# A change to a kernel

A Trainium2 kernel in raw Bass. Each change is traced through the code before it is run; then its result is given, and at the end why.

## The inputs

From the reference program:

~~~python
kernel_name = 'mk_xattn_ffn_d2_seqx_r8_96eee0'
~~~

The reference program's inputs, by name, type and shape:

~~~text
x: float32 [8, 256, 128]
ctx_1024: float32 [8, 256, 128]
itok_BxS_8_8191: int32 [8, 256]
itok_BxS2_1_8191: int32 [8, 256]
mask_BxSxS2_if1: int32 [8, 256, 256]
L0_xattn_wq_w: float32 [128, 128]
L0_xattn_wq_b: float32 [128]
L0_xattn_wk_w: float32 [128, 128]
L0_xattn_wk_b: float32 [128]
L0_xattn_wv_w: float32 [128, 128]
L0_xattn_wv_b: float32 [128]
L0_xattn_wo_w: float32 [128, 128]
L0_xattn_wo_b: float32 [128]
L0_ffn_Wg: float32 [128, 8]
L0_ffn_bg: float32 [8]
L0_ffn_W1: float32 [8, 128, 512]
L0_ffn_b1: float32 [8, 512]
L0_ffn_W2: float32 [8, 512, 128]
L0_ffn_b2: float32 [8, 128]
L1_xattn_W_q: float32 [128, 128]
L1_xattn_W_k: float32 [128, 128]
L1_xattn_W_v: float32 [128, 128]
L1_xattn_W_o: float32 [128, 128]
L1_ffn_W_fc: float32 [512, 128]
L1_ffn_W_proj: float32 [128, 512]
~~~

## The kernel

This version passes the check below. Parts that the changes do not touch are left out, as marked.

~~~python
from contextlib import ExitStack
import numpy as np
import concourse.bass as bass
from concourse import mybir
F32 = mybir.dt.float32
F16 = mybir.dt.float16
BF16 = mybir.dt.bfloat16
I32 = mybir.dt.int32
U32 = mybir.dt.uint32
ALU = mybir.AluOpType
ACT = mybir.ActivationFunctionType
AX = mybir.AxisListType
P = 128
B, S, D, H = 8, 256, 128, 16
DH = D // H
QT = S // P
NT = B * QT
HG = 4
NG = H // HG
NE, HID = 8, 512
# ... lines 21 to 25 left out
SLOT_TILES = NT + NE - 1
QK = 16.0
# ... lines 28 to 30 left out
XT_BUFS, X_BUFS, H_BUFS, HF_BUFS, Y_BUFS = 4, 3, 4, 3, 3
PARTS = 3
KB = 32
KS = KB // 4
KH = KB // 2
NPK = NG // 2
# ... lines 37 to 42 stand in the diff
        reset = np.float32(mem > np.float32(THRESHOLD))
        mem = np.float32(BETA) * mem + y - reset
        count += int(mem > np.float32(THRESHOLD))
    return count
def spike_levels():
    levels = []
    for count in range(1, STEPS + 1):
        low, high = np.float32(0.0), np.float32(2.0 * THRESHOLD)
        while np.nextafter(low, high) < high:
            middle = np.float32((np.float64(low) + np.float64(high)) / 2.0)
            low, high = (middle, high) if spikes_of(middle) < count else (low, middle)
        levels.append(float(low))
# ... lines 55 to 61 stand in the diff
        rows[r, 0] = MROW if r % 4 == 3 and r % KB // 4 < PARTS else 0.0
        rows[r, 1] = MROW if r < KB and PARTS <= r % KS < 2 * PARTS else 0.0
        rows[r, 2] = 1.0 if r % KH == DH else 0.0
    slopes = (2.0 ** (-8.0 / H)) ** np.arange(1, H + 1, dtype=np.float64)
    slope_col = np.stack([slopes[HG * g + i] for g in range(NG) for _ in range(B) for i in range(HG)]).astype(np.float32)[:, None]
    route = np.zeros((P, 4, P), np.float32)
    route[:, 0] = np.tile(np.arange(NE) - NE, NT)
    run = np.ones((NE, NT), np.float32)
# ... lines 70 to 78 stand in the diff
    names = ["norm_own", "xvar", "xrstd", "xn_ready", "xnT_done", "xnT_copied",
             "q_done", "q_copied", "k_done", "k_copied", "v_done", "v_copied", "q_hi", "q_lo",
             "k_hi", "k_lo", "k_rep", "q_tile", "p1_done", "max_done", "m_parts",
             "mT_done", "mT_copied", "m_rows", "p2_done", "exp_done", "pv_done", "o_copied", "ot_done",
             "ot_norm", "o_rc", "aT_done", "aT_copied", "op_done", "x_added"]
    if index == 1:
        names = [n for n in names if n not in ("k_done", "k_copied", "k_hi", "k_lo", "k_rep", "v_done")]
    ly = {n: sem(f"L{index}_{n}") for n in names}
    ly.update(index=index, bias=index == 0, position=index == 1)
# ... lines 88 to 91 left out
def build(nc, t, out):
    with ExitStack() as ctx:
        def sb(name, shape, dt=F32):
            return ctx.enter_context(nc.sbuf_tensor(name, shape, dt))
# ... lines 96 to 99 left out
        X = sb("X", [P, NT, D])
# ... lines 101 to 105 left out
        halves_in = sb("halves_in", [P, 3 * P], F16)
        weights_in = sb("weights_in", [P, 4 * P])
        spiking_in = sb("spiking_in", [P, 2 * HID])
        eye16 = sb("eye16", [P, P], F16)
        W = {("k", 0): first_in[:, 0:P], ("q", 0): first_in[:, P:2 * P],
# ... lines 111 to 125 left out
        q_hi = [sb(f"q_hi{i}", [P, S], F16) for i in range(2)]
        q_lo = [sb(f"q_lo{i}", [P, S], F16) for i in range(2)]
        k_hi, k_lo = sb("k_hi", [P, S], F16), sb("k_lo", [P, S], F16)
# ... lines 129 to 143 left out
        R = psum("R", [P, 2 * RING, QT, S])
        S1 = [R[:, i, :, :] for i in range(2)]
        S2 = [R[:, 2 + 2 * i:4 + 2 * i, :, :] for i in range(2)]
        M = [psum(f"M{i}", [P, 512]) for i in range(2)]
        M16 = [m[:, :].bitcast(F16) for m in M]
        pos_i = sb("pos_i", [P, S], I32)
# ... lines 150 to 152 left out
        pos_parts = sb("pos_parts", [P, KS, S], F16)
# ... lines 154 to 158 left out
        mask_any = sb("mask_any", [P, 1], I32)
# ... lines 160 to 173 left out
        bparts = sb("bparts", [P, PARTS, NE * D // P], F16)
        b2rows = sb("b2rows", [P, NE * D], F16)
        ones16 = sb("ones16", [P, P], F16)
        wg, bg = small_in[:, 4 * P:4 * P + NE], small_in[:, 4 * P + NE:4 * P + 2 * NE]
        xn2 = sb("xn2", [P, NT, D])
        before = halves_in[:, 0:2 * P].rearrange("p (a n) -> p a n", n=P)
        row16 = halves_in[:, 2 * P:3 * P]
        ones32 = sb("ones32", [P, P])
        route_c = small_in[:, 0:4 * P].rearrange("p (a n) -> p a n", n=P)
        top = sb("top", [P, NT])
        onehot = sb("onehot", [P, NT, NE], F16)
        t1 = sb("t1", [P, NT, NE])
        t2 = sb("t2", [P, NT, NE])
        first = sb("first", [P, NT])
        gate = sb("gate", [P, NT])
# ... lines 189 to 209 stand in the diff
        ys_dram = nc.dram_tensor("sorted_y", (SLOT_TILES * P, D), F32).ap()
        gT = [sb(f"gT{i}", [P, S]) for i in range(2)]
        st_all = sb("st_all", [P, NT, 6])
        mv_all = sb("mv_all", [P, NT, 2])
        ve_all = sb("ve_all", [P, NT])
        rstd_all = sb("rstd_all", [P, NT])
        xt = [xn2[:, HF_BUFS * HC + i, :] for i in range(XT_BUFS)]
        x_t = [sb(f"x_t{i}", [P, P]) for i in range(X_BUFS)]
        w1_t = [sb(f"w1_t{i}", [P, HC, P]) for i in range(X_BUFS)]
        hf = [xn2[:, i * HC:(i + 1) * HC, :].rearrange("p c d -> p (c d)") for i in range(HF_BUFS)]
# ... lines 220 to 226 stand in the diff
        moe["stored"] = [sem(f"moe_stored{i}") for i in range(Y_BUFS)]
        V_all = sb("V_all", [P, B, S])
        kv_f = [kf, xnT, qf]
        kv_rows = Pt[3][:, :, :].rearrange("p i n -> p (i n)").bitcast(F16).rearrange("p (j c s) -> p j c s", c=2, s=S)
        k_dram = nc.dram_tensor("k_rows", (B, P, NG, S), F16).ap()
        kv = {n: sem(f"kv_{n}") for n in ("done", "full", "high", "copied", "low", "stored")}
# ... lines 233 to 253 left out
        def row_bank(b, h):
            return R[:, (H * b + h) % RING, :, :]
        LAST_RING = (4, 5, 3, 1, 2)
        def key_bank(b, n):
            return R[:, LAST_RING[n % len(LAST_RING)] if b == B - 1 else RING + (H * b + n) % RING, :, :]
        def on_vector(ly, b):
            return b == B - 2 or b == B - 1 and ly["position"]
        def o_bank(b):
            return M[0] if b == B - 1 else M[1]
        def keep_running(pe, bank, n):
            for _ in range(n):
                pe.matmul(bank, ones16[:, :], ones16[:, :].unsqueeze(1).to_broadcast([P, 4, P]), start=True, stop=True)
        spare = R[:, 2 * RING - 1, :, :].rearrange("p q n -> p (q n)")
        FILLS = {(0, -1): (2, 1, 1, 1, 1, 2, 3, 3), (0, 0): (1, 1, 0, 1, 0, 0, 0, 0),
                 (1, -1): (3, 1, 1, 3, 3, 2, 3, 3), (1, 0): (1, 1, 1, 2, 2, 0, 0, 0)}
        def attention_on_tensor(pe, ly, masked, ffn=None):
            def rows_of(h):
                return slice(KB * (h % HG), KB * (h % HG) + KB)
            def p1(b, h, q):
                mm = pe.matmul(row_bank(b, h)[:, q, :], Qt[b % NBUF][rows_of(h), h // HG, q * P:(q + 1) * P],
                               Kt[b % NBUF][rows_of(h), h // HG, :], start=True, stop=not masked)
                if masked:
                    mm = pe.matmul(row_bank(b, h)[:, q, :], eye_bf[:, :], mask_bias[:, b * QT + q, :], start=False, stop=True)
                return mm
            def p2(b, pair, hh, k):
                h = 2 * (pair ^ 1) + hh
                mm = pe.matmul(key_bank(b, 2 * pair + hh)[:, k, :], Kt[b % NBUF][rows_of(h), h // HG, k * P:(k + 1) * P],
                               Qt[b % NBUF][rows_of(h), h // HG, :], start=True, stop=not masked)
                for q in range(QT if masked else 0):
                    mm = pe.matmul(key_bank(b, 2 * pair + hh)[:, k, q * P:(q + 1) * P],
# ... lines 284 to 318 left out
            def pv(b, par, g):
                pe.wait_ge(ly["exp_done"], H * b + HG * g + HG)
                tile, sub = g // 2, g % 2
                for k in range(QT):
                    for i in range(HG):
                        at = (k * NPK + tile) * 2 * (HG * KB + KH) + sub * HG * KB + i * KB
                        mm = pe.matmul(o_bank(b)[KB * i:KB * i + KB, tile * S:(tile + 1) * S], Vflat[par][:, at:at + KB],
                                       Pt[g][:, i, k * S:(k + 1) * S], start=(sub == 0 and k == 0),
                                       stop=(sub == 1 and k == QT - 1))
                mm.then_inc(ly["pv_done"], 1)
            def m_turn(b, par, half):
                pe.wait_ge(ly["m_parts"], 2 * b + half + 1)
                for q in range(QT):
                    mm = pe.transpose(M16[0][0:2 * KB, q * P:(q + 1) * P],
                                      mparts[par][:, half, q, :, :, :].rearrange("p i k g -> p (i k g)"), eye16[:, :])
                mm.then_inc(ly["mT_done"], 1)
            def slot_fn(b, par, s):
                new, nxt, cur, old, older = (exists(s, d) for d in (2, 1, 0, -1, -2))
                par1 = 1 - par
                if s == -1 and ly["bias"]:
                    pe.wait_ge(loaded_x, 16 * N_LOADS_X)
                    pe.wait_ge(inited, INIT_TILES)
                    pe.matmul(M[1][:, 0:D], vb[:, :], W["o", 0][:, :], start=True, stop=True).then_inc(ly["vb_turned"], 1)
# ... lines 342 to 368 left out
                if old:
# ... lines 370 to 372 left out
                    for n in range(QT * NPK):
                        q, tile = n // NPK, n % NPK
                        mm = pe.transpose(M[1][:, n * P:(n + 1) * P], Osb[par1][:, tile, q * P:(q + 1) * P], eye[:, :])
                    mm.then_inc(ly["ot_done"], 1)
# ... lines 377 to 380 left out
                if new:
# ... lines 382 to 388 left out
                    for q in range(QT):
                        mm = pe.transpose(M[0][:, q * P:(q + 1) * P], xn[par][:, q, :], eye[:, :])
                    mm.then_inc(ly["xnT_done"], 1)
# ... lines 392 to 407 left out
                if old:
                    pe.wait_ge(ly["ot_norm"], b)
                    for q in range(QT):
                        mm = pe.transpose(M[1][:, q * P:(q + 1) * P], attn[:, q, :], eye[:, :])
                    mm.then_inc(ly["aT_done"], 1)
# ... lines 413 to 424 left out
                if old:
                    pe.wait_ge(ly["aT_copied"], b)
                    for q in range(QT):
                        mm = pe.matmul(M[1][:, q * D:(q + 1) * D], aT[:, q * P:(q + 1) * P], W["o", ly["index"]][:, :],
                                       start=True, stop=True)
                    mm.then_inc(ly["op_done"], 1)
# ... lines 431 to 435 left out
                if nxt and ly["bias"]:
# ... lines 437 to 440 left out
                    for k in range(QT):
                        mm = pe.matmul(M[0][:, k * D:(k + 1) * D], ctxT[:, b + 1, k * P:(k + 1) * P],
                                       W["v", ly["index"]][:, :], start=True, stop=True)
                    mm.then_inc(ly["v_done"], 1)
# ... lines 445 to 478 left out
        def first_keys_on_tensor(pe, ly):
            pe.wait_ge(ctx_loaded, 16)
            pe.matmul(M[0][:, 0:S], W["k", 0][:, :], ctxT[:, 0, :], start=True, stop=True).then_inc(ly["k_done"], 1)
            keep_running(pe, spare, 2)
        KV_EARLY, KV_LAST = 3, B - 1
        KV_BANKS = (3, 5, 4, 3, 4, 5, 3, 4)
        def ahead_on_tensor(pe, start, end):
            for j in range(start, end):
# ... lines 487 to 490 left out
                for n in range(QT):
                    mm = pe.matmul(R[:, KV_BANKS[j], 1, n * D:(n + 1) * D], ctxT[:, j, n * P:(n + 1) * P], W["v", 1][:, :],
                                   start=True, stop=True)
                mm.then_inc(kv["done"], 1)
        def ahead_on_scalar(act, start, end):
            if start == 0:
                act.wait_ge(ly[0]["k_lo"], B)
                act.wait_ge(ly[0]["q_lo"], B)
            if start == KV_EARLY:
                act.wait_ge(kv["low"], KV_EARLY)
            for j in range(start, end):
                product = R[:, KV_BANKS[j], 0, :]
                act.wait_ge(kv["done"], j + 1)
                if j < KV_EARLY:
                    act.activation(kv_f[j][:, :], product, ACT.Copy, scale=QK).then_inc(kv["full"], 1)
                act.activation(kv_rows[:, j, 0, :], product, ACT.Copy, scale=QK).then_inc(kv["high"], 1)
                act.activation(V_all[:, j, :], R[:, KV_BANKS[j], 1, :], ACT.Copy).then_inc(kv["copied"], 1)
        def ahead_on_gpsimd(pool, start, end):
            for j in range(start, end):
                pool.wait_ge(kv["full"], j + 1)
                pool.wait_ge(kv["high"], j + 1)
                pool.tensor_tensor(kv_rows[:, j, 1, :], kv_f[j][:, :], kv_rows[:, j, 0, :], ALU.subtract).then_inc(kv["low"], 1)
        def ahead_on_vector(v, start, end):
            for j in range(start, end):
                v.wait_ge(kv["copied"], j + 1)
                v.scalar_tensor_tensor(kv_rows[:, j, 1, :], R[:, KV_BANKS[j], 0, :], QK, kv_rows[:, j, 0, :],
                                       ALU.mult, ALU.subtract).then_inc(kv["low"], 1)
# ... lines 518 to 546 left out
        def keys_on_scalar(act, ly, b, nxt):
# ... lines 548 to 550 left out
            act.activation(kf[:, :], M[0][:, 0:S], ACT.Identity, bias=qkbs[:, 1:2],
                           scale=QK).then_inc(ly["k_copied"], 1)
# ... lines 553 to 557 left out
        def attention_on_scalar(act, ly, ffn=None):
# ... lines 559 to 562 left out
            def slot_fn(b, par, s):
# ... lines 564 to 599 left out
                if new:
# ... lines 601 to 603 left out
                    scale, bias = QK / float(np.sqrt(DH)), qkbs[:, 0:1] if ly["bias"] else 0.0
# ... lines 605 to 693 left out
        def attention_on_vector(v, ly, ffn=None):
# ... lines 695 to 736 left out
            def slot_fn(b, par, s):
# ... lines 738 to 755 left out
                if s < 0:
# ... lines 757 to 765 left out
                    if s == -2 and ly["bias"]:
                        v.wait_ge(ly["q_hi"], 1)
                        v.wait_ge(ly["q_copied"], 1)
                        v.tensor_tensor(q_lo[par][:, :], qf[:, :], q_hi[par][:, :], ALU.subtract).then_inc(ly["q_lo"], 1)
# ... lines 770 to 779 left out
                    if s == -2 and ly["position"]:
                        v.wait_ge(ly["q_hi"], 1)
                        v.scalar_tensor_tensor(q_lo[par][:, :], M[0][:, 0:S], QK / float(np.sqrt(DH)), q_hi[par][:, :],
                                               ALU.mult, ALU.subtract).then_inc(ly["q_lo"], 1)
# ... lines 784 to 788 left out
                if s == -1 and ly["bias"]:
                    v.wait_ge(ly["vb_turned"], 1)
                    v.tensor_tensor(ob[:, :], ob[:, :], M[1][:, 0:D], ALU.add).then_inc(ly["ob_made"], 1)
# ... lines 792 to 810 left out
                if old:
# ... lines 812 to 815 left out
                    v.tensor_tensor(x, M[1][:, 0:S], x, ALU.add).then_inc(ly["x_added"], 1)
# ... lines 817 to 838 left out
        def key_rests_on_gpsimd(pool, ly, b, nxt):
# ... lines 840 to 845 left out
            pool.tensor_tensor(k_lo[:, :], kf[:, :], k_hi[:, :], ALU.subtract).then_inc(ly["k_lo"], 1)
        def attention_on_gpsimd(pool, ly):
            def part(b, par, half):
# ... lines 849 to 851 left out
                pool.tensor_scalar(mparts[par][:, half, :, :, 0, :].rearrange("p q i g -> p (q i) g"),
                                   nm[par][:, half, :, :, :].rearrange("p q i g -> p (q i) g"),
                                   1.0 / MROW, 0.0, ALU.mult, ALU.add).then_inc(ly["m_parts"], 1)
            def slot_fn(b, par, s):
# ... lines 856 to 876 left out
                if new:
# ... lines 878 to 882 left out
                    if s > -2:
                        pool.wait_ge(ly["q_hi"], b + 3)
                        pool.wait_ge(ly["q_copied"], b + 3)
                        pool.tensor_tensor(q_lo[par][:, :], qf[:, :], q_hi[par][:, :], ALU.subtract).then_inc(ly["q_lo"], 1)
# ... lines 887 to 890 left out
                if s >= 0 and nxt and ly["bias"]:
                    pool.wait_ge(ly["ob_made"], 1)
                    pool.tensor_tensor(X[:, (b + 1) * QT:(b + 2) * QT, :], X[:, (b + 1) * QT:(b + 2) * QT, :],
                                       ob[:, :].unsqueeze(1).to_broadcast([P, QT, D]), ALU.add).then_inc(ly["x_biased"], 1)
# ... lines 895 to 897 left out
                if s < 0 and nxt and ly["bias"]:
                    pool.wait_ge(ly["ob_made"], 1)
                    pool.tensor_tensor(X[:, (b + 1) * QT:(b + 2) * QT, :], X[:, (b + 1) * QT:(b + 2) * QT, :],
                                       ob[:, :].unsqueeze(1).to_broadcast([P, QT, D]), ALU.add).then_inc(ly["x_biased"], 1)
# ... lines 902 to 914 left out
        def load_weights(sp, n):
            sp.dma_start(w_ff[:, W_CHUNK * n:W_CHUNK * n + W_CHUNK, :], t["w"][:, W_CHUNK * n:W_CHUNK * n + W_CHUNK, :]) \
              .then_inc(moe["weights"], 16)
# ... lines 918 to 933 left out
        def attention_on_sync(sp, ly, late):
# ... lines 935 to 939 left out
            def slot_fn(b, par, s):
# ... lines 941 to 975 left out
                if s in late:
                    dst, src = late[s]
                    if s:
                        sp.wait_ge(loaded_late, 16 * sorted(late).index(s))
# ... lines 980 to 983 left out
        def gate_stats(v, n):
            tiles = range(GATE_PARTS[n] * QT, GATE_PARTS[n + 1] * QT)
            v.wait_ge(ly[0]["x_added"], GATE_PARTS[n + 1])
            for i in tiles:
                ii = v.bn_stats(st_all[:, i, :], X[:, i, :])
            ii.then_inc(moe["norm_own"], 1)
            v.wait_ge(moe["norm_own"], n + 1)
            for i in tiles:
                ii = v.bn_aggr(mv_all[:, i, :], st_all[:, i, :])
            ii.then_inc(moe["var"], 1)
        def gate_norms(v, start, end):
            for b in range(start, end):
                v.wait_ge(moe["rstd"], 2 * sum(b >= first for first in GATE_PARTS[1:]) + 2)
                for i in range(b * QT, b * QT + QT):
                    ii = v.tensor_scalar(xn2[:, i, :], X[:, i, :], mv_all[:, i, 0:1], rstd_all[:, i:i + 1],
                                         ALU.subtract, ALU.mult)
                ii.then_inc(moe["xn"], 1)
# ... lines 1001 to 1004 left out
        def gate_on_gpsimd(pool):
            for n in range(len(GATE_PARTS) - 1):
                ts = slice(GATE_PARTS[n] * QT, GATE_PARTS[n + 1] * QT)
                pool.wait_ge(moe["var"], n + 1)
                pool.tensor_scalar(ve_all[:, ts], mv_all[:, ts, 1], EPS, 0.0, ALU.add, ALU.add).then_inc(moe["rstd"], 1)
# ... lines 1010 to 1013 left out
        def gate_turn(pe, b):
# ... lines 1015 to 1020 left out
            for q in range(QT):
                mm = pe.transpose(gate_bank(b)[:, q, :], xn2[:, b * QT + q, :], eye[:, :])
            mm.then_inc(moe["xT"], 1)
        def gate_logits(pe, b):
            if b == 0:
                pe.wait_ge(loaded_late, 16 * N_LATE)
                pe.matmul(S1[0][:, 0, 0:NT * NE].rearrange("p (t e) -> p t e", e=NE), ones32[0:1, :],
                          bg[0:1, :].unsqueeze(1).to_broadcast([1, NT, NE]), start=True, stop=False)
            pe.wait_ge(moe["xTc"], b + 1)
            for i in range(b * QT, b * QT + QT):
                mm = pe.matmul(S1[0][:, 0, i * NE:(i + 1) * NE], gT[b % 2][:, i % QT * P:(i % QT + 1) * P], wg[:, :],
# ... lines 1032 to 1037 stand in the diff
            gate_logits(pe, B - 1)
            keep_running(pe, spare, 6)
            pe.wait_ge(moe["onehot"], 1)
            oh = onehot[:, :, :].rearrange("p t e -> p e t")
            by_expert = [m[:, 0:P].rearrange("p (e t) -> p e t", e=NE) for m in M]
# ... lines 1043 to 1054 stand in the diff
                if b >= 2:
                    act.wait_ge(moe["gm"], b - 1)
                act.activation(gT[b % 2][:, :].rearrange("p (q n) -> p q n", q=QT), gate_bank(b), ACT.Copy) \
# ... lines 1058 to 1075 stand in the diff
            num = route_c[:, 0, :].rearrange("p (t e) -> p t e", e=NE)
            step(v.tensor_reduce(top[:, :], logit[:, :, :], AX.X, ALU.max))
            step(v.tensor_tensor(t1[:, :, :], logit[:, :, :], top[:, :].unsqueeze(2).to_broadcast(te), ALU.is_equal))
            step(v.tensor_tensor(t2[:, :, :], t1[:, :, :], num, ALU.mult))
            step(v.tensor_reduce(first[:, :], t2[:, :, :], AX.X, ALU.min))
# ... lines 1081 to 1117 stand in the diff
            v.wait_ge(moe["exp"], 1)
            step(v.tensor_reduce(gsum[:, :], t2[:, :, :], AX.X, ALU.add))
            v.reciprocal(gate[:, :], gsum[:, :]).then_inc(moe["gate"], 1)
        def biases_on_gpsimd(pool):
            pool.wait_ge(loaded_late, 16 * 2)
            pool.memset(b2rows[:, :], 0.0).then_inc(moe["bsplit"], 1)
            pool.tensor_scalar(brest[:, :], braw[:, :], WS, 0.0, ALU.mult, ALU.add).then_inc(moe["bsplit"], 1)
            pool.wait_ge(moe["bsplit"], 2)
            pool.tensor_copy(bparts[:, 0, :], brest[:, :]).then_inc(parts_made, 1)
            pool.wait_ge(parts_made, 1)
            pool.tensor_tensor(brest[:, :], brest[:, :], bparts[:, 0, :], ALU.subtract).then_inc(parts_made, 1)
            pool.wait_ge(parts_made, 2)
            pool.tensor_copy(bparts[:, 1, :], brest[:, :]).then_inc(moe["bsplit"], 1)
            pool.wait_ge(moe["bsplit"], 3)
            pool.tensor_tensor(bparts[:, 2, :], brest[:, :], bparts[:, 1, :], ALU.subtract).then_inc(moe["bsplit"], 1)
        def positions_on_gpsimd(pool):
            pool.tensor_copy(pos_f[:, :], pos_i[:, :]).then_inc(parts_made, 1)
            pool.wait_ge(parts_made, 3)
            pool.tensor_scalar(pos_r[:, :], pos_f[:, :], slope[:, 0:1], SC / MROW, ALU.mult, ALU.mult).then_inc(parts_made, 1)
# ... lines 1137 to 1139 left out
            pool.tensor_tensor(pos_r[:, :], pos_r[:, :], pos_parts[:, PARTS, :], ALU.subtract).then_inc(parts_made, 1)
# ... lines 1141 to 1143 left out
            pool.tensor_tensor(pos_parts[:, PARTS + 2, :], pos_r[:, :], pos_parts[:, PARTS + 1, :], ALU.subtract).then_inc(parts_made, 1)
        def mask_raw(n):
            return Pt[n][:, :, :].rearrange("p i n -> p (i n)").bitcast(I32)
# ... lines 1147 to 1152 left out
        def mask_on_vector(v, i):
# ... lines 1154 to 1158 left out
            v.tensor_scalar(mask_bias[:, i, :], mask_raw(i // 8)[:, i % 8 * S:i % 8 * S + S], 0.0, MASKED,
                            ALU.is_equal, ALU.mult).then_inc(mk["bias"], 1)
# ... lines 1161 to 1169 left out
        def mask_on_tensor(pe):
            pe.wait_ge(mk["own"], NT + 2)
            pe.wait_ge(moe["hf"], SLOT_TILES)
            pe.matmul(S2[0][:, 0, 0, 0:1], ones32[:, :], mask_hit[:, :], start=True, stop=True).then_inc(mk["count"], 1)
        def inputs_on_gpsimd(pool, start, end):
            for j in range(start, end):
                if j >= XT_BUFS:
                    pool.wait_ge(moe["tT"], j - XT_BUFS + 1)
                pool.indirect_dma_start(xt[j % XT_BUFS], None, xn_dram,
                                        bass.IndirectOffsetOnAxis(ap=source[:, j:j + 1].bitcast(U32), axis=0)) \
                    .then_inc(moe["xt"][j % XT_BUFS], 16)
        def gather(pool, start, end):
            for i in range(start, end):
                pool.indirect_dma_start(yg[:, i, :], None, ys_dram,
# ... lines 1184 to 1192 stand in the diff
            pool.wait_ge(moe["source"], 1)
            pool.wait_ge(moe["xn_stored"], 16 * 2)
            inputs_on_gpsimd(pool, 0, XT_BUFS)
            for j in range(KV_EARLY):
                ahead_on_gpsimd(pool, j, j + 1)
                inputs_on_gpsimd(pool, XT_BUFS + j, XT_BUFS + j + 1)
            inputs_on_gpsimd(pool, XT_BUFS + KV_EARLY, SLOT_TILES)
            for j in range(2):
                values_on_gpsimd(pool, j)
            pool.wait_ge(moe["slots"], 1)
            for i in range(Y_BUFS):
                pool.wait_ge(moe["stored"][i], 16 * len(range(i, SLOT_TILES, Y_BUFS)))
            gather(pool, 0, 2 * QT)
        def is_tile(j):
            return 0 <= j < SLOT_TILES
        def tiles_loop(slot_fn):
            for s in range(-3, SLOT_TILES + 2):
                slot_fn(s)
        def normed_on_sync(sp, start, end):
            sp.wait_ge(moe["xn"], end)
            rows_out = xn_dram.rearrange("(i p) d -> p i d", p=P)
            sp.dma_start(rows_out[:, start * QT:end * QT, :], xn2[:, start * QT:end * QT, :]).then_inc(moe["xn_stored"], 16)
        def experts_on_sync(sp):
# ... lines 1216 to 1219 left out
            def slot_fn(s):
# ... lines 1221 to 1224 left out
                if 3 <= s < 3 + KV_EARLY:
# ... lines 1226 to 1230 left out
            for j in range(KV_EARLY, KV_LAST):
                ahead_high_on_sync(sp, j)
                ahead_low_on_sync(sp, j)
        def experts_on_tensor(pe):
            pe.wait_ge(moe["slots"], 2)
            pe.wait_ge(moe["weights"], 16 * B)
            pe.wait_ge(moe["brows"], 16 * PARTS)
            pe.wait_ge(kv["copied"], KV_EARLY)
# ... lines 1239 to 1246 left out
            def first(j):
# ... lines 1248 to 1251 left out
                for c in range(HC):
                    mm = pe.matmul(S2[j % H_BUFS // 2][:, j % 2, c // 2, (c % 2) * P:(c % 2 + 1) * P],
                                   w1_t[j % X_BUFS][:, c, :], x_t[j % X_BUFS][:, :], start=True, stop=True)
                mm.then_inc(moe["h"], 1)
            def turn(j):
# ... lines 1257 to 1259 left out
                pe.transpose(M[j % 2][:, 0:P], xt[j % XT_BUFS], eye[:, :]).then_inc(moe["tT"], 1)
            def second(j, e):
                pe.wait_ge(moe["hf"], j + 1)
                if j >= 2:
                    pe.wait_ge(moe["ysb"], j - 1)
                o = S1[j % 2][:, 0, 0:D]
                for c in range(HC):
# ... lines 1267 to 1273 stand in the diff
                        near[n] = e
                if s == -2:
                    first(0)
                elif s >= 0 and is_tile(s + 1):
                    first(s + 1)
# ... lines 1279 to 1283 left out
        def experts_on_scalar(act):
            act.wait_ge(moe["slots"], 2)
            for j in range(SLOT_TILES):
# ... lines 1287 to 1295 left out
        def experts_on_vector(v):
# ... lines 1297 to 1299 left out
            v.wait_ge(moe["slots"], 2)
            v.wait_ge(moe["weights"], 16 * B)
            def slot_fn(s):
                if is_tile(s + 3):
# ... lines 1304 to 1310 left out
                    v.tensor_copy(x_t[j % X_BUFS][:, :], M[j % 2][:, 0:P]).then_inc(moe["xc"], 1)
                if is_tile(s - 1):
# ... lines 1313 to 1316 left out
                    v.tensor_copy(ysb[j % Y_BUFS][:, :], S1[j % 2][:, 0, 0:D]).then_inc(moe["ysb"], 1)
# ... lines 1318 to 1322 left out
            ahead_on_vector(v, KV_EARLY, KV_EARLY + 2)
            add_experts(v, 0)
        def add_experts(v, b):
            v.wait_ge(moe[f"gathered{b}"], 16 * QT)
            for i in range(b * QT, b * QT + QT):
                ii = v.scalar_tensor_tensor(X[:, i, :], yg[:, i, :], gate[:, i:i + 1], X[:, i, :], ALU.mult, ALU.add)
            ii.then_inc(moe["x"], 1)
            v.wait_ge(moe["x"], b + 1)
        def mix_on_gpsimd(pool, b):
# ... lines 1332 to 1338 left out
            pool.tensor_tensor(X[:, b * QT:b * QT + QT, :], X[:, b * QT:b * QT + QT, :], ys, ALU.add).then_inc(moe["mixed"], 1)
# ... lines 1340 to 1345 left out
        def ffn_stats(v, n):
            tiles = range(FFN_PARTS[n] * QT, FFN_PARTS[n + 1] * QT)
            v.wait_ge(ly[1]["x_added"], FFN_PARTS[n + 1])
            for i in tiles:
                ii = v.bn_stats(st_all[:, i, :], X[:, i, :])
            ii.then_inc(ff["norm_own"], 1)
            v.wait_ge(ff["norm_own"], n + 1)
            for i in tiles:
                ii = v.bn_aggr(mv_all[:, i, :], st_all[:, i, :])
            ii.then_inc(ff["var"], 1)
        def ffn_bank(b, q):
            return S1[1][:, 0, 0:D] if b == B - 1 and q else M[b % 2][:, q * D:(q + 1) * D]
        def ffn_on_vector(v):
            levels = spike_levels()
            def spikes(b, par):
# ... lines 1361 to 1363 left out
                v.tensor_scalar(count[par][:, :], M[par][:, 0:S], levels[0], None, ALU.is_gt).then_inc(ff["level"], 1)
                for k in range(1, STEPS):
                    v.wait_ge(ff["level"], STEPS * b + k)
                    v.scalar_tensor_tensor(count[par][:, :], M[par][:, 0:S], levels[k], count[par][:, :],
                                           ALU.is_gt, ALU.add).then_inc(ff["level"], 1)
            def result(b, par):
# ... lines 1370 to 1372 left out
                v.scalar_tensor_tensor(fin[par][:, :, :].rearrange("p q d -> p (q d)"), count[par][:, :], 1.0 / STEPS,
                                       X[:, QT * b:QT * b + QT, :].rearrange("p q d -> p (q d)"),
                                       ALU.mult, ALU.add).then_inc(ff["out"], 1)
            def last_tile(q):
# ... lines 1377 to 1383 left out
                for k in range(1, STEPS):
                    v.wait_ge(ff["level"], done + k)
                    v.scalar_tensor_tensor(own, ffn_bank(b, q), levels[k], own, ALU.is_gt, ALU.add).then_inc(ff["level"], 1)
# ... lines 1387 to 1389 left out
                v.scalar_tensor_tensor(fin[par][:, q, :], own, 1.0 / STEPS, X[:, QT * b + q, :],
                                       ALU.mult, ALU.add).then_inc(ff["out"], 1)
# ... lines 1392 to 1399 left out
        def ffn_root(pool, n):
            ts = slice(FFN_PARTS[n] * QT, FFN_PARTS[n + 1] * QT)
            pool.wait_ge(ff["var"], n + 1)
            pool.tensor_scalar(ve_all[:, ts], mv_all[:, ts, 1], EPS, 0.0, ALU.add, ALU.add).then_inc(ff["rstd"], 1)
            pool.wait_ge(ff["rstd"], 2 * n + 1)
            pool.tensor_tensor(rstd_all[:, ts], ve_all[:, ts], mhalf[:, ts], ALU.pow).then_inc(ff["rstd"], 1)
        def ffn_on_gpsimd(pool):
            ffn_root(pool, 0)
            for b in range(B):
# ... lines 1409 to 1415 left out
                for i in range(b * QT, b * QT + QT):
                    ii = pool.tensor_scalar(xn[b % 2][:, i % QT, :], X[:, i, :], mv_all[:, i, 0:1], rstd_all[:, i:i + 1],
                                            ALU.subtract, ALU.mult)
                ii.then_inc(ff["xn"], 1)
        def ffn_on_tensor(pe):
            def slot_fn(b, par, s):
                if exists(s, 3):
# ... lines 1423 to 1425 left out
                    for q in range(QT):
                        mm = pe.transpose(S1[0][:, q, 0:P], xn[1 - par][:, q, :], eye[:, :])
                    mm.then_inc(ff["xT"], 1)
                if exists(s, 2):
# ... lines 1430 to 1432 left out
                    for c in range(HC):
                        mm = pe.matmul(S2[par][:, c // 2, c % 2, :], wfc[:, c * P:(c + 1) * P], gT[par][:, :],
                                       start=True, stop=True)
                    mm.then_inc(ff["h"], 1)
                if exists(s, 1):
# ... lines 1438 to 1444 left out
                    for q in range(QT):
                        for c in range(HC):
                            mm = pe.matmul(ffn_bank(b + 1, q), h2[1 - par][:, c, q * P:(q + 1) * P], wpr[:, c, :],
                                           start=(c == 0), stop=(c == HC - 1))
                        if q == QT - 1 or b + 1 == B - 1:
                            mm.then_inc(ff["y"], 1)
            return slot_fn
        def ffn_on_scalar(act):
            def slot_fn(b, par, s):
# ... lines 1454 to 1464 left out
                if exists(s, 2):
# ... lines 1466 to 1468 left out
                    act.activation(h2[par].rearrange("p c n -> p (c n)"), flat, ACT.Square).then_inc(ff["sq"], 1)
# ... lines 1470 to 1482 left out
        def _(sp):
# ... lines 1484 to 1488 left out
            late = {0: (pos_i[:, :], t["pos"]), 1: (small_in[:, :], t["small"]), 2: (halves_in[:, :], t["halves"]),
# ... lines 1490 to 1498 left out
            sp.wait_ge(moe["bsplit"], 4)
            for c in range(PARTS):
                sp.dma_start(b2rows[c:c + 1, :], bparts[:, c, :]).then_inc(moe["brows"], 16)
# ... lines 1502 to 1534 left out
        def _(v):
            v.memset(mhalf[:, :], -0.5).then_inc(inited, 1)
            v.memset(ones32[:, :], 1.0).then_inc(inited, 1)
# ... lines 1538 to 1576 left out
def kernel(**inputs):
# ... lines 1578 to 1591 left out
    weights = {}
# ... lines 1593 to 1615 left out
~~~

## The check

Each version is built for the chip and then run in the instruction-level simulator with its race detector on. The run must end, and the outputs must be finite and agree with the reference within bounds. A version can fail by a data race, a semaphore race, a deadlock, NaN or inf, wrong values, a read of memory that it has not written, or a refusal by the build. The simulator fills memory that was never written with NaN and refuses most reads of bytes that still belong to an earlier tile.

## Change 1, to the kernel above

~~~diff
--- before.py
+++ after.py
@@ -37,6 +37,8 @@
 NBUF = 3
 RING = 3
 MASKED = -1e30
+ROUNDING = 1.5 * P * 2 ** 23
+ROWS_ON_VECTOR = 10
 def spikes_of(y):
     y, mem, count = np.float32(y), np.float32(0.0), 0
     for _ in range(STEPS):
@@ -55,7 +57,8 @@
     return levels
 def constants():
     eye = np.eye(P, dtype=np.float32)
-    before = np.stack([np.triu(np.ones((P, P), np.float16), 1), np.ones((P, P), np.float16)], axis=1)
+    before = np.stack([np.triu(np.ones((P, P), np.float16), 1) - np.ones((P, P), np.float16),
+                       np.ones((P, P), np.float16)], axis=1)
     rows = np.zeros((P, 4), np.float32)
     rows[:, 3] = 1.0 / MROW
     for r in range(P):
@@ -70,9 +73,10 @@
     run[:, 0] = 0.0
     route[:, 1] = run.reshape(-1)
     route[:, 2] = np.arange(P)
-    row16 = np.tile(np.arange(P, dtype=np.float16), (P, 1))
+    row16 = np.tile(-np.arange(P, dtype=np.float16), (P, 1))
     route[:, 3, 0:NT] = np.arange(NT) * P + np.arange(P)[:, None]
     route[:, 3, NT:NT + SLOT_TILES] = np.arange(SLOT_TILES) * P
+    route[:, 3, NT + SLOT_TILES:NT + 2 * SLOT_TILES] = np.arange(SLOT_TILES) * P + ROUNDING
     return {"c_eye": eye, "c_before": before, "c_rows": rows, "c_slope": slope_col,
             "c_route": route, "c_row16": row16}
 def layer(index, sem):
@@ -189,21 +193,20 @@
         gsum = sb("gsum", [P, NT])
         cum = sb("cum", [P, NE, NT])
         rbase = sb("rbase", [P, NE, NT])
-        cnt_i = sb("cnt_i", [P, NE], I32)
-        cnt_s = sb("cnt_s", [P, NE], I32)
         ntile = sb("ntile", [P, NE])
-        tend = sb("tend", [P, NE])
-        tstart = sb("tstart", [P, NE])
+        bounds = sb("bounds", [P, NE + 1])
+        tstart, tend = bounds[:, 0:NE], bounds[:, 1:NE + 1]
+        back = sb("back", [P, NE])
         slotf = sb("slotf", [P, NT])
         slot = sb("slot", [P, NT], I32)
         cmp = sb("cmp", [P, SLOT_TILES, NE])
         expf = sb("expf", [P, SLOT_TILES])
         expert = sb("expert", [P, SLOT_TILES], I32)
-        within = sb("within", [P, NT])
+        minus_within = sb("minus_within", [P, NT])
         tile_of = sb("tile_of", [P, NT])
-        within_i = sb("within_i", [P, NT], I32)
-        is_tile_of = sb("is_tile_of", [P, NT, SLOT_TILES])
-        token_at = sb("token_at", [P, NT, SLOT_TILES], F16)
+        is_tile_of = sb("is_tile_of", [P, NT, SLOT_TILES], F16)
+        token_at = sb("token_at", [P, NT - ROWS_ON_VECTOR, SLOT_TILES], F16)
+        row_gap = sb("row_gap", [P, NT - ROWS_ON_VECTOR, P], F16)
         is_row = sb("is_row", [P, NT, P], F16)
         source = sb("source", [P, SLOT_TILES], I32)
         xn_dram = nc.dram_tensor("normed_x", (NT * P, D), F32).ap()
@@ -220,7 +223,7 @@
         ysb = [sb(f"ysb{i}", [P, D]) for i in range(Y_BUFS)]
         yg = w_ff[:, 0:NT, :]
         moe = {n: sem(f"moe_{n}") for n in (
-            "weights", "bsplit", "brows", "xn_stored", "rows_known", "tiles_marked", "tokens_known", "sourced", "source",
+            "weights", "bsplit", "brows", "xn_stored", "rows_known", "tiles_marked", "tokens_known", "tiles_of", "row_gaps", "rows_marked", "sourced", "source",
             "norm_own", "var", "rstd", "xn", "xT", "xTc", "gm",
             "r", "exp", "gate", "onehot", "ranks", "slots", "tT", "xc", "w1", "h", "hf", "y", "ysb", "gathered0", "gathered1", "gathered2", "gathered3", "gathered", "x", "scaled", "mixed")}
         moe["xt"] = [sem(f"moe_xt{i}") for i in range(XT_BUFS)]
@@ -1032,6 +1035,7 @@
                                start=False, stop=i == NT - 1)
             mm.then_inc(moe["gm"], 1)
         def gate_on_tensor(pe):
+            free_bank = R[:, 2, :, :].rearrange("p q n -> p (q n)")
             gate_logits(pe, B - 2)
             keep_running(pe, spare, 5)
             gate_turn(pe, B - 1)
@@ -1043,12 +1047,19 @@
             pe.matmul(by_expert[1], before[:, 1, :], oh, start=True, stop=True).then_inc(moe["ranks"], 1)
             pe.matmul(by_expert[0], before[:, 0, :], oh, start=True, stop=True).then_inc(moe["ranks"], 1)
             ahead_on_tensor(pe, 0, KV_EARLY)
+            keep_running(pe, free_bank, 4)
+            pe.wait_ge(moe["tiles_marked"], 1)
+            for i in range(ROWS_ON_VECTOR):
+                if i % 5 == 0:
+                    pe.wait_ge(moe["rows_known"], i // 5 + 1)
+                pe.matmul(S1[1][:, 0, 0:SLOT_TILES], is_row[:, i, :], is_tile_of[:, i, :], start=(i == 0), stop=False)
             pe.wait_ge(moe["tokens_known"], 1)
-            for i in range(NT):
-                if i % 4 == 0:
-                    pe.wait_ge(moe["rows_known"], i // 4 + 1)
-                mm = pe.matmul(S1[1][:, 0, 0:SLOT_TILES], is_row[:, i, :], token_at[:, i, :], start=(i == 0), stop=(i == NT - 1))
+            pe.wait_ge(moe["rows_marked"], 1)
+            for i in range(ROWS_ON_VECTOR, NT):
+                mm = pe.matmul(S1[1][:, 0, 0:SLOT_TILES], is_row[:, i, :], token_at[:, i - ROWS_ON_VECTOR, :],
+                               start=False, stop=(i == NT - 1))
             mm.then_inc(moe["sourced"], 1)
+            keep_running(pe, free_bank, 14)
         def gate_copies(act, start, end):
             for b in range(start, end):
                 act.wait_ge(moe["xT"], b + 1)
@@ -1058,18 +1069,32 @@
                    .then_inc(moe["xTc"], 1)
         def gate_on_scalar(act):
             gate_copies(act, GATE_AHEAD, B)
-            act.wait_ge(moe["r"], 5)
+            act.wait_ge(moe["r"], 7)
             act.activation(t2[:, :, :].rearrange("p t e -> p (t e)"), t1[:, :, :].rearrange("p t e -> p (t e)"),
                            ACT.Exp).then_inc(moe["exp"], 1)
             act.wait_ge(warmed, 1)
             act.activation(table_warm[:, :], mhalf[:, 0:1], ACT.Silu).then_inc(warmed, 1)
-            ahead_on_scalar(act, 0, KV_EARLY)
+            ahead_on_scalar(act, 0, 1)
+            rows_on_scalar(act)
+            ahead_on_scalar(act, 1, KV_EARLY)
+        def rows_on_scalar(act):
+            act.wait_ge(moe["tiles_of"], 2)
+            for i in range(ROWS_ON_VECTOR, NT):
+                ii = act.activation(row_gap[:, i - ROWS_ON_VECTOR, :], row16[:, :], ACT.Square,
+                                    bias=minus_within[:, i:i + 1], scale=-1.0)
+            ii.then_inc(moe["row_gaps"], 1)
+            act.wait_ge(moe["row_gaps"], 1)
+            act.activation(is_row[:, ROWS_ON_VECTOR:NT, :].rearrange("p i n -> p (i n)"),
+                           row_gap[:, :, :].rearrange("p i n -> p (i n)"), ACT.Relu, bias=1.0, scale=-1.0) \
+               .then_inc(moe["rows_marked"], 1)
         def route_on_vector(v):
             count = [0]
             def step(ins):
                 ins.then_inc(moe["r"], 1)
                 count[0] += 1
                 v.wait_ge(moe["r"], count[0])
+            step(v.memset(tstart[:, 0:1], 0.0))
+            step(v.memset(back[:, :], -ROUNDING))
             v.wait_ge(moe["gm"], B)
             logit = S1[0][:, 0, 0:NT * NE].rearrange("p (t e) -> p t e", e=NE)
             te = [P, NT, NE]
@@ -1081,37 +1106,34 @@
             v.tensor_tensor(onehot[:, :, :], num, first[:, :].unsqueeze(2).to_broadcast(te), ALU.is_equal).then_inc(moe["onehot"], 1)
             step(v.tensor_tensor(t1[:, :, :], logit[:, :, :], top[:, :].unsqueeze(2).to_broadcast(te), ALU.subtract))
             v.wait_ge(moe["ranks"], 1)
-            tot = M[1][:, 0:P].rearrange("p (e t) -> p e t", e=NE)
             step(v.tensor_tensor_scan(cum[:, :, :].rearrange("p e t -> p (e t)"), route_c[:, 1, :], M[1][:, 0:P],
                                       0.0, ALU.mult, ALU.add))
-            step(v.tensor_scalar(cnt_i[:, :], cum[:, :, NT - 1], float(P - 1), None, ALU.add))
-            step(v.tensor_scalar(cnt_s[:, :], cnt_i[:, :], -P, None, ALU.bitwise_and))
-            step(v.tensor_copy(ntile[:, :], cnt_s[:, :]))
-            step(v.tensor_tensor_scan(tend[:, :], ones32[:, 0:NE], ntile[:, :], 0.0, ALU.mult, ALU.add))
-            step(v.tensor_tensor(tstart[:, :], tend[:, :], ntile[:, :], ALU.subtract))
-            step(v.tensor_tensor(rbase[:, :, :], cum[:, :, :], tot, ALU.subtract))
-            step(v.tensor_tensor(rbase[:, :, :], rbase[:, :, :], tstart[:, :].unsqueeze(2).to_broadcast([P, NE, NT]), ALU.add))
+            step(v.tensor_scalar(ntile[:, :], cum[:, :, NT - 1], (P - 1) / 2, ROUNDING, ALU.add, ALU.add))
+            step(v.tensor_tensor_scan(tend, back[:, :], ntile[:, :], 0.0, ALU.add, ALU.add))
+            step(v.tensor_tensor(rbase[:, :, :], cum[:, :, :], tstart.unsqueeze(2).to_broadcast([P, NE, NT]), ALU.add))
             v.wait_ge(moe["ranks"], 2)
             step(v.tensor_tensor(cum[:, :, :], M[0][:, 0:P].rearrange("p (e t) -> p e t", e=NE), rbase[:, :, :], ALU.add))
             step(v.tensor_tensor(cum[:, :, :], cum[:, :, :], onehot[:, :, :].rearrange("p t e -> p e t"), ALU.mult))
             step(v.tensor_reduce(slotf[:, :], cum[:, :, :].rearrange("p e t -> p t e"), AX.X, ALU.add))
-            v.tensor_copy(slot[:, :], slotf[:, :]).then_inc(moe["slots"], 1)
-            v.wait_ge(moe["slots"], 1)
-            step(v.tensor_scalar(within_i[:, :], slot[:, :], P - 1, None, ALU.bitwise_and))
-            step(v.tensor_copy(within[:, :], within_i[:, :]))
-            step(v.tensor_tensor(tile_of[:, :], slotf[:, :], within[:, :], ALU.subtract))
+            v.tensor_scalar(tile_of[:, :], slotf[:, :], -(P - 1) / 2, ROUNDING, ALU.add, ALU.add).then_inc(moe["tiles_of"], 1)
+            v.wait_ge(moe["tiles_of"], 1)
+            v.scalar_tensor_tensor(minus_within[:, :], tile_of[:, :], -ROUNDING, slotf[:, :], ALU.add, ALU.subtract) \
+                .then_inc(moe["tiles_of"], 1)
             ij = [P, NT, SLOT_TILES]
             v.tensor_tensor(is_tile_of[:, :, :], tile_of[:, :].unsqueeze(2).to_broadcast(ij),
-                            route_c[:, 3, NT:NT + SLOT_TILES].unsqueeze(1).to_broadcast(ij), ALU.is_equal) \
+                            route_c[:, 3, NT + SLOT_TILES:NT + 2 * SLOT_TILES].unsqueeze(1).to_broadcast(ij), ALU.is_equal) \
                 .then_inc(moe["tiles_marked"], 1)
-            for i in range(NT):
-                ii = v.tensor_scalar(is_row[:, i, :], row16[:, :], within[:, i:i + 1], None, ALU.is_equal)
-                if i % 4 == 3:
+            v.wait_ge(moe["tiles_of"], 2)
+            for i in range(ROWS_ON_VECTOR):
+                ii = v.tensor_scalar(is_row[:, i, :], row16[:, :], minus_within[:, i:i + 1], route_c[:, 3, i:i + 1],
+                                     ALU.is_equal, ALU.mult)
+                if i % 5 == 4:
                     ii.then_inc(moe["rows_known"], 1)
             v.wait_ge(moe["sourced"], 1)
             v.tensor_copy(source[:, :], S1[1][:, 0, 0:SLOT_TILES]).then_inc(moe["source"], 1)
+            v.tensor_copy(slot[:, :], slotf[:, :]).then_inc(moe["slots"], 1)
             je = [P, SLOT_TILES, NE]
-            step(v.tensor_tensor(cmp[:, :, :], tend[:, :].unsqueeze(1).to_broadcast(je),
+            step(v.tensor_tensor(cmp[:, :, :], tend.unsqueeze(1).to_broadcast(je),
                                  route_c[:, 3, NT:NT + SLOT_TILES].unsqueeze(2).to_broadcast(je), ALU.is_le))
             step(v.tensor_reduce(expf[:, :], cmp[:, :, :], AX.X, ALU.add))
             v.tensor_scalar(expert[:, :], expf[:, :], float(NE - 1), None, ALU.min).then_inc(moe["slots"], 1)
@@ -1184,9 +1206,10 @@
                                         bass.IndirectOffsetOnAxis(ap=slot[:, i:i + 1].bitcast(U32), axis=0)) \
                     .then_inc(moe[f"gathered{i // QT}" if i < MIX * QT else "gathered"], 16)
         def tokens_on_gpsimd(pool):
-            ij = [P, NT, SLOT_TILES]
+            late = NT - ROWS_ON_VECTOR
             pool.wait_ge(moe["tiles_marked"], 1)
-            pool.tensor_tensor(token_at[:, :, :], is_tile_of[:, :, :], route_c[:, 3, 0:NT].unsqueeze(2).to_broadcast(ij),
+            pool.tensor_tensor(token_at[:, :, :], is_tile_of[:, ROWS_ON_VECTOR:NT, :],
+                               route_c[:, 3, ROWS_ON_VECTOR:NT].unsqueeze(2).to_broadcast([P, late, SLOT_TILES]),
                                ALU.mult).then_inc(moe["tokens_known"], 1)
         def gather_on_gpsimd(pool):
             tokens_on_gpsimd(pool)
@@ -1267,7 +1290,6 @@
                     pe.matmul(o, hf[j % HF_BUFS][:, c * P:(c + 1) * P], second_weights(e, c), start=(c == 0), stop=False)
                 pe.matmul(o, ones16[:, :], b2rows[:, bass.ds(e * D, D)], start=False, stop=True).then_inc(moe["y"], 1)
             near = {}
-            keep_running(pe, spare, 8)
             def slot_fn(s):
                 if s >= 1 and (s - 1) % 4 == 0 and is_tile(s - 1):
                     for n, e in enumerate(experts_of(s - 1, min(4, SLOT_TILES - s + 1))):
~~~

### Trace

1. The hunks, in order.
 - Constants: `ROUNDING = 1.5 * P * 2 ** 23` (1.5·2^30) and `ROWS_ON_VECTOR = 10`.
 - `before[:, 0]` becomes strict upper triangle minus ones; `row16` is negated; `route[:, 3]` gains columns 39 to 61.
 - Buffers: `cnt_i`, `cnt_s`, `within_i` go; `bounds` [P, 9] holds `tstart` and `tend`; `back`, `minus_within`, `row_gap` are new; `is_tile_of` becomes F16; `token_at` shrinks to 6 tiles.
 - Semaphores `tiles_of`, `row_gaps`, `rows_marked` are added.
 - `gate_on_tensor`: fills on `R[:, 2]`, and the source matmuls split 10 and 6.
 - `gate_on_scalar`: `r` threshold 5 to 7, and `rows_on_scalar` between KV products 0 and 1.
 - `route_on_vector`: two memsets, rounding arithmetic, a later `slot` copy.
 - `tokens_on_gpsimd`: only tiles 10 to 15.
 - `experts_on_tensor`: `keep_running(pe, spare, 8)` removed.

2. Does the rounding give tile counts? fp32 spacing between 2^30 and 2^31 is 2^7 = 128, and ROUNDING is a multiple of it. `ntile` is cum + 63.5 + ROUNDING. Count 0 gives 63.5, rounded to 0. Count 1 gives 64.5, rounded to 128. Count 128 gives 191.5, rounded to 128; 129 gives 192.5, rounded to 256. An integer plus 63.5 never hits a tie at 64 mod 128. This is the old ceiling, plus ROUNDING.

3. The scan `tensor_tensor_scan(tend, back[:, :], ntile[:, :], 0.0, ALU.add, ALU.add)` forms (back + state) + ntile. First trip: −ROUNDING + 0 + (ROUNDING + n0) = n0. Later states are multiples of 128 up to 2944, so state − ROUNDING has magnitude within the binade with spacing 128 and is exact. `tend` is `bounds[:, 1:9]`, so `tstart[:, e]` reads the previous end, and `tstart[:, 0:1]` is the memset zero. All nine columns are written before `rbase` reads them; each `step` waits on its own increment.

4. Is the rank still exclusive? `cum` is the running total including the current tile. The old code subtracted `tot`. The new `before[:, 0]` subtracts ones, so M[0] holds (earlier tokens in the tile) − (total of the tile). Sum: cum + tstart + earlier − total, the same number. −1 and 0 are exact in F16. The `tot` read of M[1] disappears, and M[0] is still read after `v.wait_ge(moe["ranks"], 2)`.

5. `tile_of` = slotf − 63.5 + ROUNDING. With slotf = 128a + w, w = 0 gives −63.5 and w = 127 gives +63.5; both round to 128a. `minus_within` = (tile_of − ROUNDING) − slotf = −w. Columns 39 to 61 of `route[:, 3]` hold 128a + ROUNDING, exact in fp32, and 61 is below 128. The slice `NT + SLOT_TILES:NT + 2 * SLOT_TILES` is 39:62, so equality marks the right tile.

6. Row marks on VectorE: `row16` is −r, compared with −w, then multiplied by `route_c[:, 3, i:i + 1]`. The −0.0 at r = 0 equals 0. For i = 9 the largest token is 1279, exact in F16. Both pointer scalars are fp32, which the Trainium skill's Vector engine page requires to match. `minus_within` is waited for with `v.wait_ge(moe["tiles_of"], 2)`, so no stale scalar read arises.

7. Row marks on ScalarE: scale −1 and bias −w give (r − w)², at most 127² = 16129, finite in F16, and at least 1 when r differs from w. Relu(1 − gap) is 1 or 0. `row_gap` is written by six ACTIVATEs, the last incrementing `row_gaps`; the Trainium skill's PSUM page calls the ScalarE queue strict FIFO, and the flat read follows `act.wait_ge(moe["row_gaps"], 1)`. Could `bias=1.0` be refused? The Trainium skill's ScalarE page allows immediate scale and bias; the printed code shows only 0.0 or pointers elsewhere, and how the builder materialises 1.0 is not shown. A small risk remains here.

8. Is `row16` loaded when ScalarE reads it? `gate_logits(pe, 0)` waits `loaded_late` at 16·N_LATE, its products lead to `gm`, VectorE waits `gm` at B, and ScalarE waits on `tiles_of`. The order is transitive.

9. The source matmuls. For i = 0 to 9: token-valued `is_row` times F16 `is_tile_of`. For i = 10 to 15: 0/1 `is_row` times `token_at[:, i - 10, :]`, indices 0 to 5. `tokens_on_gpsimd` multiplies tiles 10 to 15 by the matching tokens (2047 at most, exact). Only i = 0 has start and only i = 15 has stop. Empty slots sum to 0 as before. `rows_known` is incremented at i = 4 and 9 and waited for as 1 and 2 at i = 0 and 5. `tiles_marked`, `tokens_known` and `rows_marked` cover the other operands.

10. The `r` count: the memsets make 1 and 2, `top` 3, `t1` 4, `t2` 5, `first` 6, the `onehot` write none, the subtraction 7. `act.wait_ge(moe["r"], 7)` therefore meets the finished `t1`, and `t2` was last read at 6, before Exp overwrites it.

11. Does `R[:, 2]` collide? Each `R[:, n]` is 2·256·4 = 2 KiB, one bank. KV products 0 to 2 use 3, 5 and 4; sources use 1; logits 0. TensorE reaches the fill after `onehot`, which follows `gm` at B, hence `xTc` at B, so every gate copy is finished whatever bank `gate_bank` names. Layer 0's readers of bank 2 finished before `x_added` for the last batch. After the 14 fills, `first(0)` writes `S2[0][:, 0]`, the same bank, from the same engine in program order. The old `spare` is `R[:, 5]`, KV product 1's bank, and it is not used while that product is pending. Deleting the 8 later fills takes no increment away.

12. Deadlock? ScalarE does product 0 (needs `kv["done"]` 1), then waits `tiles_of` 2. TensorE issued both rank matmuls before `ahead_on_tensor`, so VectorE can reach `tiles_of` without ScalarE, except for the earlier gate copies. TensorE then waits for `tiles_marked`, `rows_known`, `tokens_known`, `rows_marked`; GpSimd supplies tokens before waiting on `source`. VectorE waits `sourced`, then `exp`, already issued. Lines 487 to 490 are left out; the first three products occupy distinct banks, so no bank reuse shows a dependence on `copied`.

13. `slots`: the `slot` copy comes first, then `expert`, both from VectorE. Two waited steps lie between, and the queue is FIFO, so value 1 means `slot`. The printed GpSimd wait for 1 follows `source`, so the later increment closes no cycle.

14. Space: −64 −28 +32 −64 −736 −460 +1536 = +216 bytes a partition, small; the total cannot be formed. Three semaphores are added to a set whose full count is not visible. GpSimd's new F16 times fp32 operands are in SBUF.

15. Weighing: the riskiest new access is ScalarE's `minus_within` and `row16` read, closed by `act.wait_ge(moe["tiles_of"], 2)`, and the fill into `R[:, 2]`, closed by `onehot` and program order. What remains is the unprinted `bias=1.0` handling. The forecast is a pass.

Verdict before the run: it passes the check (chance of passing: 85 in 100).

### Result

The version passed the check. It also gave the right result on a Trainium2 chip.

## Why change 1 passed

A near version failed with a data race:

~~~text
PsumBankConflict: PSUM bank conflict (core 0): Activation READ(R) and the earlier PE WRITE(R) both use PSUM bank 5, partitions 0-31, and nothing orders them: the earlier instruction is PE instruction #1019 and engine Activation is only synchronized with PE instructions through #1012.
Prior Instruction I-6085 :  PE Matmult out=[dt.float32@R_set+2560:[[3072, 128], [1, 512]]] in=[dt.float16@ones16_set:[[128, 128], [0, 4], [1, 128]], dt.float16@ones16_set:[[128, 128], [1, 128]]] start_tensor_calc=True stop_tensor_calc=True tile_size=(128, 128) tile_position=(0, 0) 
[cut]
~~~

From that version to this one:

~~~diff
--- before.py
+++ after.py
@@ -38,5 +38,5 @@
 RING = 3
 MASKED = -1e30
-ROUNDING = float(P * 2 ** 23)
+ROUNDING = 1.5 * P * 2 ** 23
 ROWS_ON_VECTOR = 10
 def spikes_of(y):
@@ -1036,4 +1036,5 @@
             mm.then_inc(moe["gm"], 1)
         def gate_on_tensor(pe):
+            free_bank = R[:, 2, :, :].rearrange("p q n -> p (q n)")
             gate_logits(pe, B - 2)
             keep_running(pe, spare, 5)
@@ -1047,5 +1048,5 @@
             pe.matmul(by_expert[0], before[:, 0, :], oh, start=True, stop=True).then_inc(moe["ranks"], 1)
             ahead_on_tensor(pe, 0, KV_EARLY)
-            keep_running(pe, spare, 4)
+            keep_running(pe, free_bank, 4)
             pe.wait_ge(moe["tiles_marked"], 1)
             for i in range(ROWS_ON_VECTOR):
@@ -1059,5 +1060,5 @@
                                start=False, stop=(i == NT - 1))
             mm.then_inc(moe["sourced"], 1)
-            keep_running(pe, spare, 14)
+            keep_running(pe, free_bank, 14)
         def gate_copies(act, start, end):
             for b in range(start, end):
~~~

The easiest place to break is the PSUM bank that the added fills write. `ahead_on_tensor(pe, 0, KV_EARLY)` puts products 0, 1 and 2 in `KV_BANKS` 3, 5 and 4. ScalarE now copies only product 0, runs `rows_on_scalar`, and reads products 1 and 2 later. No printed line makes TensorE wait for `kv["copied"]` before the fills.

`free_bank = R[:, 2, :, :]...` keeps this right: bank 2 holds none of these products, the logits (bank 0) or the sources (bank 1). The next printed user, `first(0)`, is a TensorE write.

The near version filled `spare`, which is `R[:, 2 * RING - 1]`, bank 5. Its message shows a PE write at `R_set+2560`; 2560 / 512 = 5, and the `ones16` operands identify `keep_running`. The Activation read is likely one of product 1's copies, which wait only for `kv["done"]` at 2, before the fill. The rule is in the message and in the Trainium skill's PSUM page: two engines on one bank and quadrant must be ordered. The changed `ROUNDING` line has no part in this message. It mends a separate fault of values: with 2^30, slot 0 gives 2^30 − 63.5, which lies below 2^30 where the fp32 spacing is 64, so `tile_of` would round to 2^30 − 64.

The removed `keep_running(pe, spare, 8)` was safe because `pe.wait_ge(kv["copied"], KV_EARLY)` stood above it.

The trace in hindsight. The forecast was right. Step 11 decided it: it recounted `R[:, 2]` as one 2 KiB bank, separated it from banks 3, 5 and 4, and named `spare` as product 1's bank. The result settles step 7's doubt about `bias=1.0`, step 14's open space total and semaphore count, and step 12's reliance on left-out lines before the KV products: the version built and ran to the end. Step 11's claim that layer 0's readers of bank 2 had finished rested partly on left-out attention lines. The chip run of this version was right; the near version's chip behaviour is not run.

To carry over. When filler matmuls are added or moved, or the reader of a PSUM product is delayed, compute the filler's bank and check that no other engine still has an unwaited read of that bank.
